# A change to a kernel

A Trainium2 kernel in raw Bass. Each change is traced through the code before it is run; then its result is given, and at the end why.

## The inputs

From the reference program:

~~~python
kernel_name = 'mk_xattn_ffn_d1_seqx_r8_4426e5'
~~~

The reference program's inputs, by name, type and shape:

~~~text
x: float32 [64, 128, 128]
ctx_1024: float32 [64, 120, 128]
mask_BxS2_bf0: bool [64, 120]
L0_xattn_Wq: float32 [128, 128]
L0_xattn_bq: float32 [128]
L0_xattn_Wk: float32 [128, 128]
L0_xattn_bk: float32 [128]
L0_xattn_Wv: float32 [128, 128]
L0_xattn_bv: float32 [128]
L0_xattn_Wo: float32 [128, 128]
L0_xattn_bo: float32 [128]
L0_ffn_Wr: float32 [8, 128]
L0_ffn_W1: float32 [8, 128, 512]
L0_ffn_b1: float32 [8, 512]
L0_ffn_W2: float32 [8, 512, 128]
L0_ffn_b2: float32 [8, 128]
~~~

## The kernel

This version passes the check below. Parts that the changes do not touch are left out, as marked.

~~~python
from contextlib import ExitStack
import concourse.bass as bass
from concourse import mybir
F32 = mybir.dt.float32
F32R = mybir.dt.float32r
U32 = mybir.dt.uint32
I32 = mybir.dt.int32
BF16 = mybir.dt.bfloat16
ALU = mybir.AluOpType
ACT = mybir.ActivationFunctionType
AX = mybir.AxisListType
P = 128
MASKED = -float(2**100)
EPS = 1e-5
class At:
    def __init__(self, pair, parity):
        self.pair, self.parity = pair, parity
# ... lines 18 to 20 left out
    def count(self, each, more=0):
        return self.pair * (2 * each) + (self.parity * each + more)
    def uses(self, each, more=0):
        return self.pair * each + (each + more)
def moe_attention(nc, x, ctx, mask, Wq, bq, Wk, bk, Wv, bv, Wo, bo, Wr, W1, b1, W2, b2, out):
    B, S, D = x.shape
    KL = ctx.shape[1]
    E, _, HID = W1.shape
# ... lines 29 to 37 stand in the diff
    NTOK = B * S
    TN = TB // P
    NT = (2 * NTOK + E * (TB - 1)) // TB
    REGION = NTOK + TB
    SPARE = E * REGION
    ROW = D + 4
    NOWHERE = 1 << 20
    NQ = B // TN
    SCALE = float(DH) ** -0.5
    N2 = 2 * S
    K2 = 2 * KL
    KW = 256
    with ExitStack() as st:
        sb = lambda name, shape, dt=F32: st.enter_context(nc.sbuf_tensor(name, shape, dt))
        sem = lambda name: st.enter_context(nc.semaphore(name))
        two = lambda name: [sem(f"{name}{k}") for k in range(2)]
        xres = sb("xres", [P, B, D])
        x2s = sb("x2s", [P, N2])
        ctxin = [sb(f"ctxin{k}", [KL, 2, D]) for k in range(2)]
        xn = [sb(f"xn{k}", [P, 2, D]) for k in range(2)]
        rows = [sb(f"rows{k}", [P, 2, 2, ROW]) for k in range(2)]
# ... lines 59 to 67 stand in the diff
        pt_all = [sb(f"pt{k}", [P, J, S]) for k in range(NP)]
        pt = [p[0:KL] for p in pt_all]
        mx = sb("mx", [P, 2, G, J])
        negm = [sb(f"negm{k}", [J * G * 2, 2, S], F32R) for k in range(2)]
        ots = [sb(f"ots{k}", [P, G, S]) for k in range(2)]
        rden = sb("rden", [P, G, J])
        on = sb("on", [P, H, DH])
# ... lines 75 to 88 stand in the diff
        ident = sb("ident", [P, P])
        wrT = sb("wrT", [P, E])
        wrraw = sb("wrraw", [E, D])
# ... lines 92 to 109 left out
        before = sb("before", [P, E], BF16)
# ... lines 111 to 135 left out
        bsb = sb("bsb", [P, E, HC + 1])
        wsp = sb("wsp", [P, 2, 2, HID], F32R)
        hid = sb("hid", [P, 2, HID])
        braw = hid[0:E * (HC + 1), 0, 0:P]
        b1tile = [sb(f"b1tile{k}", [P, HC]) for k in range(2)]
        b2tile = [sb(f"b2tile{k}", [P, 1]) for k in range(2)]
        idt = [sb(f"idt{k}", [P, TN], I32) for k in range(2)]
        idn = [sb(f"idn{k}", [P, TN], I32) for k in range(2)]
# ... lines 144 to 153 stand in the diff
        NY = 4
        wflat = flat(wsp, "p k w n").bitcast(F32).rearrange("p (k b d) -> p k b d", k=NY, b=TN)
        yin = [pt_all, [wflat[:, k] for k in range(NY)]]
        bank = [st.enter_context(nc.psum_tensor(f"bank{k}", [P, 512], F32)) for k in range(8)]
        wide = bank[0:3]
        scores = bank[3:5]
        heads = bank[5]
        small = bank[6:8]
        ysum = (bank[5], bank[7])
# ... lines 163 to 168 stand in the diff
        wr_T, prep2 = sem("wr_T"), sem("prep2")
# ... lines 170 to 177 stand in the diff
        ot_taken, ott_full, rc_done, on_done = sem("ot_taken"), sem("ott_full"), sem("rc_done"), sem("on_done")
        ont_full, ont_taken, wo_full, x1_done = sem("ont_full"), sem("ont_taken"), sem("wo_full"), sem("x1_done")
        x2t_full, x2t_taken, rl_full, rl_taken = sem("x2t_full"), sem("x2t_taken"), sem("rl_full"), sem("rl_taken")
        top_max, top_sub, top_exp, top_chain, routed = (sem(k) for k in ("top_max", "top_sub", "top_exp", "top_chain", "routed"))
        pos_full, pos_taken, pos_chain, pos_done, hot_done, kept = (
            sem(k) for k in ("pos_full", "pos_taken", "pos_chain", "pos_done", "hot_done", "kept"))
        scat, rows2, ids_done = two("scat"), sem("rows2"), sem("ids_done")
        zrow_done, spare_done, b_in = sem("zrow_done"), sem("spare_done"), sem("b_in")
        wraw_in, wsplit, wsave = sem("wraw_in"), sem("wsplit"), sem("wsave")
        cnt_full, tables, tail_done = sem("cnt_full"), sem("tables"), sem("tail_done")
        x_tile, w1_tile, w2_tile, y_out = two("x_tile"), two("w1_tile"), two("w2_tile"), two("y_out")
        xt_full, xt_hi, xt_lo, id_done, idn_done = (sem(k) for k in ("xt_full", "xt_hi", "xt_lo", "id_done", "idn_done"))
        h_full, h_hi, h_val, h_lo = sem("h_full"), sem("h_hi"), sem("h_val"), sem("h_lo")
        yt_full, yt_taken, yr_full, yr_taken = sem("yt_full"), sem("yt_taken"), sem("yr_full"), sem("yr_taken")
        y_in, fin_a, fin_b = [sem(f"y_in{k}") for k in range(4)], sem("fin_a"), sem("fin_b")
# ... lines 193 to 195 left out
        maskd = nc.dram_tensor("maskd", (B, KL), F32R, kind="Internal").ap()
        out_done = sem("out_done")
# ... lines 198 to 214 left out
        def alone(eng, semaphore, value):
            if not isinstance(value, int):
                value = eng.to_reg(value)
                eng.wait_ge(ident_done, 2)
            eng.wait_ge(semaphore, value)
# ... lines 220 to 223 left out
        def exists(s, back):
            return s is None or 0 <= s + back < NCH
        block = st.enter_context(nc.Block())
        @block.sync
        def _(sp):
            def load_x(c):
                sp.dma_start(xres[:, bass.ds(c.count(2), 2), :],
                             x[bass.ds(c.count(2), 2), :, :].rearrange("b s d -> s b d")).then_inc(x_in[c.parity], 16)
# ... lines 232 to 234 left out
            for k, b in enumerate((bq, bk)):
                sp.dma_start(brow[:, k, :], b.rearrange("(a n) -> a n", a=1).to_broadcast([2, D])).then_inc(w_in, 16)
            sp.dma_start(wrraw[:, :], Wr).then_inc(w_in, 16)
            sp.dma_start(masku[:, :], mask).then_inc(mask_in, 16)
            sp.dma_start(braw[0:E * HC, :], b1.rearrange("e (c p) -> (e c) p", p=P)).then_inc(b_in, 16)
            sp.dma_start(braw[E * HC:E * HC + E, :], b2).then_inc(b_in, 16)
            sp.dma_start(bvb[:, :], bv.rearrange("(a n) -> a n", a=1).to_broadcast([P, D])).then_inc(w_in2, 16)
            sp.dma_start(bob[:, :], bo.rearrange("(a n) -> a n", a=1).to_broadcast([P, D])).then_inc(w_in2, 16)
            def load_ctx(c):
                sp.dma_start(ctxin[c.parity][:, :, :],
                             ctx[bass.ds(c.count(2), 2), :, :].rearrange("b s d -> s b d")).then_inc(ctx_in[c.parity], 16)
# ... lines 246 to 249 left out
            sp.dma_start(maskd.bitcast(F32), maskf[:, :].bitcast(F32)).then_inc(mask_dram, 16)
            sp.wait_ge(mask_dram, 16)
            sp.wait_ge(zrow_done, 2)
            sp.dma_start(xd[SPARE:SPARE + TB, :].rearrange("(p n) w -> p n w", p=P), zrows[:, :, :]).then_inc(spare_done, 16)
            def slot(s, n):
                if n in WSLOTS:
                    e = WSLOTS[n]
                    if e >= 1:
                        sp.wait_ge(wsplit, 2 * e)
# ... lines 259 to 264 stand in the diff
                    load_x(s + 4)
# ... lines 266 to 299 stand in the diff
            slots(sp, slot)
            sp.wait_ge(tables, 1)
            for e in range(E):
                row = sp.value_load(tab_t[0:1, e:e + 1], min_val=0, max_val=SPARE - TB)
                sp.dma_start(xd[bass.ds(row, TB), :].rearrange("(p n) w -> p n w", p=P), zrows[:, :, :]).then_inc(tail_done, 16)
# ... lines 305 to 311 left out
            def step(t, n):
                ahead = range(0, 4) if n == -1 else (3,)
                for d in ahead:
                    if has(n, d - 1):
                        em = expert(t + (d - 1))
                    if has(n, d):
                        f = t + d
                        e = expert(f)
                        row = sp.value_load(tab_r[0:1, bass.ds(f.count(1), 1)], min_val=0, max_val=SPARE)
# ... lines 321 to 323 left out
                        sp.dma_start(xrow[f.parity][:, :, :],
                                     xd[bass.ds(row, TB), :].rearrange("(p n) w -> p n w", p=P)).then_inc(x_tile[f.parity], 16)
                        if third(n, d):
                            sp.wait_ge(h_full, f.count(HC, -HC))
                        sp.dma_start(wtile[f.parity][:, :, 0, :].bitcast(F32),
                                     wd.bitcast(F32)[bass.ds(e, 1)].rearrange("a p (k w n) -> (a p) k w n", k=2, w=2)[:, :, 0, :]).then_inc(w1_tile[f.parity], 16)
                    if has(n, d - 1):
# ... lines 331 to 333 left out
                        sp.dma_start(wtile[m.parity][:, :, 1, :].bitcast(F32),
                                     wd.bitcast(F32)[bass.ds(em, 1)].rearrange("a p (k w n) -> (a p) k w n", k=2, w=2)[:, :, 1, :]).then_inc(w2_tile[m.parity], 16)
                    if has(n, d):
                        if third(n, d):
                            sp.wait_ge(h_val, f.count(HC, -HC))
                        sp.dma_start(b1tile[f.parity][:, :], bsb[:, bass.ds(e, 1), 0:HC].rearrange("p a c -> p (a c)")).then_inc(w1_tile[f.parity], 16)
                    if has(n, d - 1):
                        if third(n, d - 1):
                            sp.wait_ge(yt_taken, m.count(1, -1))
                        sp.dma_start(b2tile[m.parity][:, :], bsb[:, bass.ds(em, 1), HC:HC + 1].rearrange("p a c -> p (a c)")).then_inc(w2_tile[m.parity], 16)
# ... lines 344 to 347 left out
            def load_y(k, q):
                for i in range(2):
                    sp.dma_start(yin[i][k][:, :, :],
                                 yd[bass.ds(q * TB + i * NTOK, TB), :].rearrange("(b t) d -> t b d", t=P)).then_inc(y_in[k], 16)
# ... lines 352 to 358 left out
        def _(pool):
            g = nc.gpsimd
            g.memset(ident[:, :], 0.0).then_inc(ident_done, 1)
            pool.wait_ge(ident_done, 1)
# ... lines 363 to 369 stand in the diff
            for k in range(2):
                g.memset(vs[k][:, :, :, DH:DH + 1], 1.0).then_inc(vs_zero, 1)
            g.memset(trif[:, :], 1.0).then_inc(kept, 1)
# ... lines 373 to 377 left out
            g.memset(zrows[:, :, D:D + 1].bitcast(I32), NOWHERE).then_inc(zrow_done, 1)
            for k in range(2):
                g.memset(rows[k][:, :, :, D:ROW], 0.0).then_inc(kept, 1)
            g.iota(eidx[:, :], [[1, E]], base=0, channel_multiplier=0, allow_small_or_imprecise_dtypes=True).then_inc(kept, 1)
            g.iota(region[:, :], [[REGION, E]], base=0, channel_multiplier=0, allow_small_or_imprecise_dtypes=True).then_inc(kept, 1)
            g.iota(idf[:, :], [[S, 2], [NTOK, 2]], base=0, channel_multiplier=1, allow_small_or_imprecise_dtypes=True).then_inc(kept, 1)
            g.iota(thr[:], [[0, E], [TB, NTOK // TB]], base=0, channel_multiplier=0, allow_small_or_imprecise_dtypes=True).then_inc(kept, 1)
            g.iota(tix[:], [[1, NT], [0, E]], base=0, channel_multiplier=0, allow_small_or_imprecise_dtypes=True).then_inc(kept, 1)
            pool.wait_ge(kept, 9)
            def slot(s, n):
                if exists(n, 2):
# ... lines 389 to 391 left out
                    alone(pool, lnx_done, c.count(1, 1))
                    for b in range(2):
                        xb = xres[:, bass.ds(c.count(2, b), 1), :]
                        last = g.tensor_tensor(xb, xb, bob[:, :].rearrange("p (a d) -> p a d", a=1), ALU.add)
                    last.then_inc(xbo_done, 1)
                if exists(n, 2):
# ... lines 398 to 404 stand in the diff
                if n in WSLOTS:
                    e = WSLOTS[n]
                    pool.wait_ge(wraw_in, 32 * (e + 1))
                    if e >= 1:
                        pool.wait_ge(wsave, 16 * e)
                    g.tensor_scalar(wsp[:, 0], hid[:], 1.0, 0.0, ALU.mult, ALU.add).then_inc(wsplit, 1)
                    pool.wait_ge(wsplit, 2 * e + 1)
                    g.tensor_tensor(wsp[:, 1], hid[:], wsp[:, 0], ALU.subtract).then_inc(wsplit, 1)
                if exists(n, -1):
# ... lines 414 to 416 left out
                    g.tensor_scalar(rw[:, :, 1, 0:D], rw[:, :, 0, 0:D], 1.0, 0.0, ALU.mult, ALU.add).then_inc(rows2, 1)
                    g.tensor_scalar(rw[:, :, :, D:D + 1].bitcast(I32).rearrange("p b k a -> p (b k a)"), idf[:, :], 1.0, 0.0, ALU.mult, ALU.add).then_inc(rows2, 1)
                    alone(pool, rows2, r.count(3, 2))
                    g.tensor_scalar(idf[:, :], idf[:, :], 1.0, float(N2), ALU.mult, ALU.add).then_inc(rows2, 1)
# ... lines 421 to 429 left out
            def keep_places(t, n, d):
# ... lines 431 to 435 left out
                g.tensor_copy(idt[f.parity][:, :], xrow[f.parity][:, :, D:D + 1].bitcast(I32).rearrange("p n a -> p (n a)")).then_inc(id_done, 1)
# ... lines 437 to 457 left out
        def _(dve):
            v = nc.vector
            chain = [0]
            def link(ins):
                chain[0] += 1
                ins.then_inc(dve_chain, 1)
                dve.wait_ge(dve_chain, chain[0])
            def put(ins):
                chain[0] += 1
                ins.then_inc(dve_chain, 1)
            def settle():
                dve.wait_ge(dve_chain, chain[0])
            def normalise(m, first):
                s, k = m
                src = small[0][:, :].rearrange("p (h r) -> p h r", h=H)
# ... lines 473 to 475 left out
                v.reciprocal(rden[:].rearrange("p g j -> p (g j)"), src[:, :, DH]).then_inc(rc_done, 1)
# ... lines 477 to 479 left out
                v.tensor_tensor(on[:], src[:, :, 0:DH],
                                rden[:].rearrange("p g (j a) -> p (g j) a", a=1).to_broadcast([P, H, DH]),
                                ALU.mult).then_inc(on_done, 1)
            def residual(m):
# ... lines 484 to 486 left out
                xb = xres[:, bass.ds(s.count(2, k), 1), :].rearrange("p a d -> p (a d)")
                v.tensor_tensor(xb, small[1][:, 0:D], xb, ALU.add).then_inc(x1_done, 1)
            def slot(s, n):
# ... lines 490 to 492 left out
                def lower_qk():
                    if not exists(n, 2):
# ... lines 495 to 507 stand in the diff
                        return
                    dve.wait_ge(ln_chain, (s + 3).count(LN, 3 + k))
                    if k == 0:
                        v.tensor_scalar(nve[:, :], ve[:, :], -0.5, None, ALU.mult)
                        last = v.tensor_scalar(vbits[:, :], ve[:, :].bitcast(I32), 1, None, ALU.logical_shift_right)
                    elif k == 1:
                        last = v.tensor_scalar(ys[0][:, :].bitcast(I32), vbits[:, :], -1.0, float(0x5F3759DF), ALU.mult, ALU.add)
                    elif k % 3 == 2:
                        last = v.tensor_tensor(yy[:, :], ys[(k - 2) // 3 % 2][:, :], ys[(k - 2) // 3 % 2][:, :], ALU.mult)
# ... lines 517 to 523 left out
                def route(k):
# ... lines 525 to 529 left out
                    elif k == 1:
                        dve.wait_ge(top_exp, r.count(1, 1))
                        v.tensor_reduce(tsum[:, :], tope[:], op=ALU.add, axis=AX.X).then_inc(top_chain, 1)
# ... lines 533 to 542 left out
                    elif k == 4:
                        dve.wait_ge(top_chain, r.count(6, 4))
                        v.tensor_tensor(rows[r.parity][:, :, :, D + 1], tope[:, :, 0:2],
                                        tinv[:].rearrange("p (b a) -> p b a", a=1).to_broadcast([P, 2, 2]),
                                        ALU.mult).then_inc(routed, 1)
# ... lines 548 to 585 left out
                def norm_x1():
                    if exists(n, -1):
# ... lines 588 to 591 left out
                        if exists(n, -3):
                            dve.wait_ge(scat[m.parity], m.uses(64, -64))
# ... lines 594 to 607 left out
                if exists(n, 3):
                    f = s + 3
                    dve.wait_ge(x_in[f.parity], f.uses(16))
# ... lines 611 to 623 left out
                if todo:
                    alone(dve, ln_chain, (s + 3).count(LN, 1))
                    for b, src in todo:
                        last = v.bn_aggr(mv[:, b, :], stats[:, b, :])
                    last.then_inc(ln_chain, 1)
                if todo:
                    dve.wait_ge(ln_chain, (s + 3).count(LN, 2))
                    v.tensor_scalar(ve[:, :], mv[:, :, 1], EPS, None, ALU.add).then_inc(ln_chain, 1)
                newton(0)
                newton(1)
                newton(2)
# ... lines 635 to 641 stand in the diff
                    if u < 4:
                        newton(2 * u + 3)
                    if u in (0, 7):
# ... lines 645 to 653 left out
                if exists(n, 1):
                    dve.wait_ge(nm_full, c.count(1, 1))
                    nsrc = small[0][0:J * G * 2, 0:S]
                    v.tensor_scalar(negm[k][:, 0, :], nsrc, -1.0, None, ALU.mult).then_inc(nm_split, 1)
                    dve.wait_ge(nm_split, c.count(2, 1))
                    v.scalar_tensor_tensor(negm[k][:, 1, :], nsrc, -1.0, negm[k][:, 0, :], ALU.mult, ALU.subtract).then_inc(nm_split, 1)
                if exists(n, -1):
# ... lines 661 to 671 left out
                    v.tensor_tensor(topd[:], top[:], top[:, :, 0:1].to_broadcast([P, 2, E]), ALU.subtract).then_inc(top_sub, 1)
# ... lines 673 to 675 left out
            put(v.memset(mv[:], 1.0))
            for k in range(2):
                put(v.memset(xcT[k][:, N2 + K2:N2 + KW], 0.0))
            link(v.memset(stats[:], 1.0))
            dve.wait_ge(ident_done, 2)
# ... lines 681 to 700 stand in the diff
            dve.wait_ge(w_in2, 32)
            dve.wait_ge(bo_done, 3)
            v.tensor_tensor(bob[:, :], bank[4][:, 0:D], bob[:, :], ALU.add).then_inc(bo_done, 1)
# ... lines 704 to 710 stand in the diff
            dve.wait_ge(wr_T, 2)
            put(v.tensor_copy(bsb[:, :, 0:HC], small[0][:, E:E + E * HC].rearrange("p (e c) -> p e c", e=E)))
            put(v.tensor_copy(bsb[:, :, HC:HC + 1], small[0][:, E + E * HC:2 * E + E * HC].rearrange("p (e a) -> p e a", a=1)))
            v.tensor_copy(wrT[:, :], small[0][:, 0:E]).then_inc(prep, 1)
            dve.wait_ge(kept, 9)
            put(v.tensor_copy(tri[:, :], trif[:, :]))
            put(v.memset(ones[:, :], 1.0))
            link(v.memset(before[:, :], 0.0))
# ... lines 719 to 736 left out
            v.tensor_tensor(tab_t[:, :], cnt[:, :], region[0:1, :], ALU.add).then_inc(tables, 1)
            def lower(t, c):
                dve.wait_ge(h_val, t.count(HC, c + 1))
                v.tensor_tensor(hhl[:, 1, c, :], hid[:, c % 2, :], hhl[:, 0, c, :], ALU.subtract).then_inc(h_lo, 1)
            def lower_x(t):
                dve.wait_ge(xt_hi, t.count(1, 1))
                v.tensor_tensor(xTl[t.parity], bank[4][:, :], xTh[t.parity], ALU.subtract).then_inc(xt_lo, 1)
            def step(t, n):
                if n == -1:
                    lower_x(t + 1)
                for c in range(HC):
# ... lines 748 to 751 left out
                    if c == 2 and has(n, -1):
                        p = t + -1
                        dve.wait_ge(yr_full, p.count(1, 1))
                        if third(n, -1):
                            dve.wait_ge(y_out[p.parity], p.uses(64, -64))
                        dve.wait_ge(idn_done, p.count(1, 1))
                        v.tensor_tensor(yrow[p.parity][:], bank[6][:, :].rearrange("p (n d) -> p n d", n=TN),
                                        shn[p.parity][:].rearrange("p (n a) -> p n a", a=1).to_broadcast([P, TN, D]), ALU.mult).then_inc(yr_taken, 1)
                if has(n, 0):
# ... lines 761 to 763 left out
                    v.tensor_scalar(yT[:, :], ysum[t.parity][:, :], b2tile[t.parity][:, 0:1], None, ALU.add).then_inc(yt_taken, 1)
            tiles(dve, step)
            def combine(k, it):
                q = it * NY + k
                dve.wait_ge(y_in[k], it * 32 + 32)
                for i, done in enumerate((fin_a, fin_b)):
# ... lines 770 to 772 left out
                    v.tensor_tensor(xb, yin[i][k][:, :, :], xb, ALU.add).then_inc(done, 1)
# ... lines 774 to 777 left out
        def _(act):
            a = nc.scalar
            act.wait_ge(w_in, 7 * 16)
            for raw, halves in ((1, wk2), (0, wq2)):
# ... lines 782 to 793 stand in the diff
                    if t >= NP or n != 0:
                        act.wait_ge(pv_done, s.count(8, t - NP + 1))
                    a.activation(pt[t % NP][:].rearrange("p j q -> p (j q)"), scores[t % 2][0:KL, :], ACT.Exp,
# ... lines 797 to 802 stand in the diff
                    if t < 7:
# ... lines 804 to 813 stand in the diff
                        act.wait_ge(v_full, c.count(1, 1))
                        if n is None or n >= 1:
                            act.wait_ge(pv_done, s.count(8))
                        a.activation(vs[c.parity][:, :, :, 0:DH].rearrange("p b h d -> p (b h) d"),
                                     small[0][0:KL, 0:2 * D].rearrange("p (b h d) -> p (b h) d", b=2, h=H), ACT.Copy).then_inc(v_taken, 1)
                    if t == 2 and exists(n, 2):
                        f = s + 2
                        act.wait_ge(tx_full, f.count(1, 1))
                        if n is None or n >= 0:
                            act.wait_ge(hl_done, s.count(1, 1))
                            act.wait_ge(v_full, s.count(1, 1))
                        a.activation(xcT[f.parity][:, 0:N2 + K2], small[1][:, 0:N2 + K2], ACT.Copy).then_inc(tx_taken, 1)
                    if t == 6 and exists(n, 0):
                        take_on(s, 0)
                    if t == 6 and exists(n, -1):
# ... lines 829 to 831 left out
                        a.activation(x2s[:, :], small[0][:, 0:N2], ACT.Copy).then_inc(x2t_taken, 1)
# ... lines 833 to 837 left out
            def take_heads(s, b, n):
# ... lines 839 to 841 left out
                a.activation(ots[b][:].rearrange("p g q -> p (g q)"), heads[:, :], ACT.Copy).then_inc(ot_taken, 1)
            def take_on(s, k):
# ... lines 844 to 848 left out
                a.activation(onT[:, :], small[1][:, 0:S], ACT.Copy).then_inc(ont_taken, 1)
            slots(act, slot)
            def upper_x(t, n, d):
                f = t + d
                act.wait_ge(xt_full, f.count(1, 1))
                if third(n, d):
                    act.wait_ge(h_full, f.count(HC, -HC))
                a.activation(xTh[f.parity], bank[4][:, :], ACT.Copy).then_inc(xt_hi, 1)
            def step(t, n):
# ... lines 858 to 860 left out
                for c in range(HC):
                    if has(n, 1):
                        if c == 0:
                            act.wait_ge(w1_tile[f.parity], f.uses(32))
                        bias = b1tile[f.parity][:, c:c + 1]
                        act.wait_ge(h_full, f.count(HC, c + 1))
                        a.activation(hhl[:, 0, c, :], bank[c][:, :], ACT.Gelu, bias=bias).then_inc(h_hi, 1)
                        if c >= 2 or n != -1:
                            act.wait_ge(h_lo, f.count(HC, c - 1))
                        a.activation(hid[:, c % 2, :], bank[c][:, :], ACT.Gelu, bias=bias).then_inc(h_val, 1)
# ... lines 871 to 873 left out
            with act.Fori(0, NQ) as q:
                act.wait_ge(fin_b, q + 1)
                act.dma_start(out[bass.ds(q * TN, TN), :, :].rearrange("b s d -> s b d"),
                              xres[:, bass.ds(q * TN, TN), :]).then_inc(out_done, 16)
            act.wait_ge(out_done, 16 * NQ)
        @block.tensor
        def _(pe):
            t_ = nc.tensor
            pe.wait_ge(ident_done, 2)
            pe.wait_ge(w_in, 7 * 16)
            pe.wait_ge(b_in, 32)
            t_.transpose(small[0][:, 0:E], wrraw[:, :], ident[0:E, 0:E]).then_inc(wr_T, 1)
            nb = E * (HC + 1)
            t_.transpose(small[0][:, E:E + nb], braw[:, :], ident[0:nb, 0:nb]).then_inc(wr_T, 1)
            pe.wait_ge(w_in2, 32)
# ... lines 889 to 921 stand in the diff
                elif n != -1:
                    pe.wait_ge(on_done, (c + -1).count(2))
                for b in range(2):
                    last = t_.matmul(small[0][0:KL, b * D:(b + 1) * D],
                                     xcT[c.parity][:, N2 + b * KL:N2 + (b + 1) * KL], wraw[:, 2, :], start=True, stop=True)
                last.then_inc(v_full, 1)
            def turn_heads(s, k):
                pe.wait_ge(ot_taken, s.count(2, k + 1))
                for g in range(G):
                    last = t_.transpose(small[0][:, g * P:(g + 1) * P], ots[k % 2][:, g, :], ident[:, :])
                last.then_inc(ott_full, 1)
            def turn_on(s, k):
                pe.wait_ge(on_done, s.count(2, k + 1))
                t_.transpose(small[1][:, 0:S], on[:].rearrange("p h d -> p (h d)"), ident[:, :]).then_inc(ont_full, 1)
# ... lines 936 to 958 stand in the diff
                if g == 0 and not (n == 0 and b == 0):
                    pe.wait_ge(ot_taken, s.count(2, b))
                for j in range(J):
                    last = t_.matmul(heads[R * j:R * j + R, g * S:(g + 1) * S], vs[s.parity][:, b, G * g + j, :],
                                     pt[t % NP][:, j, :], start=True, stop=True, tile_position=(0, R * j))
# ... lines 964 to 975 stand in the diff
                    turn_on(s, -1)
                if exists(n, 0):
                    by_key(s, 0, n)
                    by_key(s, 1, n)
                if exists(n, -1):
                    project_out(s, -1)
                for t in range(8):
                    if exists(n, 0):
# ... lines 984 to 991 stand in the diff
                        pe.wait_ge(ctx_in[f.parity], f.uses(16))
                        if exists(n, -1):
                            pe.wait_ge(x1_done, s.count(2, 0))
                        elif n != -2:
                            pe.wait_ge(tx_taken, n + 2)
                        for b in range(2):
                            t_.transpose(small[1][:, b * S:(b + 1) * S], xn[f.parity][:, b, :], ident[:, :])
# ... lines 999 to 1008 stand in the diff
                            pe.wait_ge(tx_taken, s.count(1, 3))
                        else:
                            pe.wait_ge(x1_done, s.count(2, 0) if exists(n, -1) else 2 * NCH)
# ... lines 1012 to 1014 left out
                        for b in range(2):
                            dst = small[1][:, 16 + b * E:16 + (b + 1) * E]
                            t_.matmul(dst, tri[:, :], taken[:, b, :], start=True, stop=False)
# ... lines 1018 to 1041 left out
                    if exists(n, 1) and t == 7:
                        pe.wait_ge(w_free, c.count(8, 8))
# ... lines 1044 to 1049 left out
                        t_.transpose(small[0][0:J * G * 2, 0:S], mx[:].rearrange("p b g j -> p (b g j)"), ident[:, :]).then_inc(nm_full, 1)
# ... lines 1051 to 1132 left out
~~~

## The check

Each version is built for the chip and then run in the instruction-level simulator with its race detector on. The run must end, and the outputs must be finite and agree with the reference within bounds. A version can fail by a data race, a semaphore race, a deadlock, NaN or inf, wrong values, a read of memory that it has not written, or a refusal by the build. The simulator fills memory that was never written with NaN and refuses most reads of bytes that still belong to an earlier tile. The race detector takes semaphore waits and drains, with what follows from them, as order. Queue order serves between TensorE's matmuls and transposes, except in the row-tile case below; on another engine it does not order a compute instruction's write after an earlier compute instruction's read, whatever the distance. It also counts as data races, when nothing orders them, two engines on one PSUM bank and 32-partition quadrant, reads included; two matmuls from different row tiles of one tiling mode into one bank and quadrant; and two Pool instructions in which different Q7 cores both read or both write the same 16 partitions, the cores being counted from each operand's start partition. A wait on an engine's compute instruction covers its earlier compute instructions. Most reads of SBUF or PSUM bytes last written under another tensor's name are refused, padding included.

## Change 1, to the kernel above

~~~diff
--- before.py
+++ after.py
@@ -29,9 +29,8 @@
     H, DH = 16, 8
     G, J = 4, 4
     R = 32
-    MSK, MHI, MLO = 31, 3, 7
-    KIND = 4
-    UNITS, PROJ = 9, 5
+    MHI, MLO, MSK = 24, 25, 26
+    BQ = (1, 2, 0, 1, 2, 0, 1, 0)
     NCH = B // 2
     HC = HID // P
     TB = 512
@@ -59,9 +58,11 @@
         xcT = [sb(f"xcT{k}", [P, N2 + KW]) for k in range(2)]
         xcTh = [sb(f"xcTh{k}", [P, N2 + KW], F32R) for k in range(2)]
         xcTl = [sb(f"xcTl{k}", [P, N2 + KW], F32R) for k in range(2)]
-        comp = sb("comp", [P, 4, KW], F32R)
-        dense = [sb(f"dense{k}", [P, G, 2, KW], F32R) for k in range(2)]
-        blk = [sb(f"blk{k}", [P, G, J, 2, KW], F32R) for k in range(2)]
+        comp = [sb(f"comp{k}", [P, N2 + KW], F32R) for k in ("hi", "lo")]
+        qs = [sb(f"qs{k}", [P, 2, G, S], F32R) for k in range(2)]
+        ks = [sb(f"ks{k}", [P, G, K2], F32R) for k in range(2)]
+        qb = [sb(f"qb{k}", [P, 2, G, J, S], F32R) for k in range(2)]
+        kb = [sb(f"kb{k}", [P, G, J, K2], F32R) for k in range(2)]
         vs_all = [sb(f"vs{k}", [P, 2, H, R]) for k in range(2)]
         vs = [v[0:KL] for v in vs_all]
         NP = 4
@@ -75,14 +76,18 @@
         onT = sb("onT", [P, S])
         wq2 = [sb(f"wq{k}", [P, D], F32R) for k in ("hi", "lo")]
         wk2 = [sb(f"wk{k}", [P, D], F32R) for k in ("hi", "lo")]
+        selq = [sb(f"selq{k}", [P, G, J, R], F32R) for k in ("hi", "lo")]
+        selk = [sb(f"selk{k}", [P, G, J, R], F32R) for k in ("hi", "lo")]
         wraw = sb("wraw", [P, 4, D])
         brow = sb("brow", [2, 2, D])
         augw = sb("augw", [2, D], F32R)
-        aug = [sb(f"aug{k}", [P, D], F32R) for k in "qk"]
+        bias = [sb(f"bias{k}", [P, D], F32R) for k in "qk"]
+        augk = sb("augk", [P, J, R], F32R)
+        augx = [sb(f"augx{k}", [P, KW], F32R) for k in range(2)]
         ones2 = sb("ones2", [P, N2], F32R)
         masku = sb("masku", [B, KL], mask.dtype)
         maskf = sb("maskf", [B, KL], F32R)
-        rowsel = [sb(f"rowsel{k}", [P, 1]) for k in "qk"]
+        qcol = sb("qcol", [P, 1])
         bvb = sb("bvb", [P, D])
         bvT = sb("bvT", [P, P])
         bob = sb("bob", [P, D])
@@ -144,10 +149,10 @@
         sht = [sb(f"sht{k}", [P, TN]) for k in range(2)]
         shn = [sb(f"shn{k}", [P, TN]) for k in range(2)]
         flat = lambda t, spec: t[:].rearrange(f"{spec} -> p ({spec[2:]})")
-        kflat = [blk[k][:].rearrange("p g j w n -> p (g j w n)") for k in range(2)]
+        kflat = [flat(kb[k], "p g j n") for k in range(2)]
         wtile = [kflat[k][:, 0:4 * HID].rearrange("p (k w n) -> p k w n", k=2, w=2) for k in range(2)]
         xTh, xTl = ([kflat[k][:, 4 * HID + i * TB:4 * HID + (i + 1) * TB] for k in range(2)] for i in range(2))
-        hhl = kflat[0][:, 4 * HID + 2 * TB:4 * HID + 2 * TB + 2 * HC * TB].rearrange("p (k c t) -> p k c t", k=2, c=HC)
+        hhl = flat(qb[0], "p b g j q").rearrange("p (k c t) -> p k c t", k=2, c=HC)
         xrow = [rows[k][:].rearrange("p a b w -> p (a b) w") for k in range(2)]
         yT = flat(ots[0], "p g q")
         yrow = [vs_all[0][:, k].rearrange("p h r -> p (h r)").rearrange("p (n d) -> p n d", n=TN) for k in range(2)]
@@ -163,6 +168,7 @@
         w_in, w_in2 = sem("w_in"), sem("w_in2")
         x_in, ctx_in = two("x_in"), two("ctx_in")
         mask_in, mask_f, mask_dram = sem("mask_in"), sem("mask_f"), sem("mask_dram")
+        mask_row = two("mask_row")
         ident_done, pool_done, bo_done = sem("ident_done"), sem("pool_done"), sem("bo_done")
         wst_hi, vs_zero = sem("wst_hi"), sem("vs_zero")
         prep = sem("prep")
@@ -170,8 +176,9 @@
         lnx_done, ln2_done, ln_chain, dve_chain = sem("lnx_done"), sem("ln2_done"), sem("ln_chain"), sem("dve_chain")
         tx_full, tx_taken, hi_done, hl_done, xbo_done = (sem(k) for k in ("tx_full", "tx_taken", "hi_done", "hl_done", "xbo_done"))
         w_full, w_free = sem("w_full"), sem("w_free")
-        comp_hi, comp_lo, drow_set = sem("comp_hi"), sem("comp_lo"), sem("drow_set")
-        drow, blks, mrow = two("drow"), two("blks"), two("mrow")
+        comp_full, comp_hi, comp_lo = sem("comp_full"), sem("comp_hi"), sem("comp_lo")
+        unit_full, unit_free = sem("unit_full"), sem("unit_free")
+        qblk, kblk, mrow = two("qblk"), two("kblk"), two("mrow")
         v_full, v_taken = sem("v_full"), sem("v_taken")
         mx_done, nm_full, nm_split = sem("mx_done"), sem("nm_full"), sem("nm_split")
         b_full, exp_done, pv_done = sem("b_full"), sem("exp_done"), sem("pv_done")
@@ -259,6 +266,14 @@
                     sp.dma_start(hid[:, 0, :], W1[e]).then_inc(wraw_in, 16)
                     sp.dma_start(hid[:, 1, :].rearrange("p (c n) -> p c n", c=HC),
                                  W2[e].rearrange("(c p) n -> p c n", p=P)).then_inc(wraw_in, 16)
+                if exists(n, 2):
+                    c = s + 2
+                    if n is None or n >= 0:
+                        sp.wait_ge(unit_full, s.count(4, 2))
+                    if n is not None and n < 0:
+                        sp.wait_ge(prep, 1)
+                    sp.dma_start(augx[c.parity][2:3, 0:K2].bitcast(F32).rearrange("a (b k) -> a b k", b=2),
+                                 maskd.bitcast(F32)[bass.ds(c.count(2), 2), :].rearrange("(a b) k -> a b k", a=1)).then_inc(mask_row[c.parity], 16)
                 if exists(n, 4):
                     if exists(n, 2):
                         sp.wait_ge(lnx_done, s.count(1, 3))
@@ -266,34 +281,23 @@
                 if exists(n, 3) and (n is None or n >= -1):
                     sp.wait_ge(tx_full, s.count(1, 2))
                     load_ctx(s + 3)
-                if exists(n, 2):
-                    c = s + 2
-                    k = c.parity
-                    if n is None or n >= 0:
-                        sp.wait_ge(b_full, s.count(8, 8))
-                    else:
-                        sp.wait_ge(drow_set, 4)
-                    sp.dma_start(dense[k][MSK:P:R, :, 1, 0:K2].bitcast(F32),
-                                 maskd.bitcast(F32)[bass.ds(c.count(2), 2), :].rearrange("(a c b) k -> a c (b k)", a=1, c=1)
-                                 .to_broadcast([J, G, K2])).then_inc(drow[k], 16)
-                    sp.wait_ge(comp_lo, c.count(1, 1))
-                    for part, src in enumerate((comp[:, 1:4:2, :], comp[:, 1:3, :], comp[:, 0:4:3, :])):
-                        for g in range(G):
-                            sp.dma_start(dense[k][part:P:KIND, g].bitcast(F32),
-                                         src[R * g:R * g + R].bitcast(F32)).then_inc(drow[k], 16)
-                    sp.wait_ge(drow[k], c.uses(16 * (1 + 3 * G)))
-                    if n is not None and n < 0:
-                        sp.wait_ge(pool_done, 2)
-                    for j in range(J):
-                        sp.dma_start(blk[k][R * j:R * j + R, :, j].bitcast(F32).rearrange("p g w n -> p g (w n)"),
-                                     dense[k][R * j:R * j + R].bitcast(F32).rearrange("p g w n -> p g (w n)")).then_inc(blks[k], 16)
                 if exists(n, 1):
                     c = s + 1
+                    for ready, dense, blocks, done in ((2, ks, kb, kblk), (4, qs, qb, qblk)):
+                        sp.wait_ge(unit_free, c.count(4, ready))
+                        if n is not None and n < 1:
+                            sp.wait_ge(pool_done, 4)
+                        for j in range(J):
+                            src, dst = (x[c.parity][R * j:R * j + R] for x in (dense, blocks))
+                            if blocks is qb:
+                                src, dst = src.rearrange("p b g q -> p (b g) q"), dst.rearrange("p b g j q -> p (b g) j q")
+                            sp.dma_start(dst[:, :, j, :].bitcast(F32), src.bitcast(F32)).then_inc(done[c.parity], 16)
                     sp.wait_ge(nm_split, c.count(2, 2))
-                    for half, row in enumerate((MHI, MLO)):
-                        for b in range(2):
-                            sp.dma_start(blk[c.parity][row:row + 1, :, :, 0, b * S:(b + 1) * S].bitcast(F32).rearrange("a g j q -> a (g j) q"),
-                                         negm[c.parity][b * G * J:(b + 1) * G * J, half, :].bitcast(F32)).then_inc(mrow[c.parity], 16)
+                    sp.wait_ge(qblk[c.parity], c.uses(64))
+                    for half in range(2):
+                        row = MHI + half
+                        sp.dma_start(qb[c.parity][row:row + 1].rearrange("a b g j q -> a (b g j) q").bitcast(F32),
+                                     negm[c.parity][:, half, :].bitcast(F32)).then_inc(mrow[c.parity], 16)
                 if n in WSLOTS:
                     sp.wait_ge(wsplit, 2 * (WSLOTS[n] + 1))
                     sp.dma_start(wd[WSLOTS[n]].bitcast(F32), wsp[:].rearrange("p k w n -> p (k w n)").bitcast(F32)).then_inc(wsave, 16)
@@ -363,7 +367,8 @@
             g.affine_select(out=ident[:, :], in_=ident[:, :], compare_op=ALU.not_equal, fill=1.0, base=0,
                             pattern=[[-1, P]], channel_multiplier=1).then_inc(ident_done, 1)
             for k in range(2):
-                g.memset(blk[k][:].bitcast(F32), 0.0).then_inc(pool_done, 1)
+                g.memset(kb[k][:, :, :, :].bitcast(F32), 0.0).then_inc(pool_done, 1)
+                g.memset(qb[k][:].bitcast(F32), 0.0).then_inc(pool_done, 1)
             for k in range(2):
                 g.memset(vs[k][:], 0.0).then_inc(vs_zero, 1)
             pool.wait_ge(vs_zero, 2)
@@ -398,7 +403,7 @@
                     k = c.parity
                     pool.wait_ge(tx_taken, c.count(1, 1))
                     if n is None or n >= 0:
-                        alone(pool, w_full, s.count(UNITS, 1))
+                        alone(pool, comp_full, s.count(1, 1))
                     g.tensor_scalar(xcTh[k][:, :], xcT[k][:, :], 1.0, 0.0, ALU.mult, ALU.add).then_inc(hi_done, 1)
                     alone(pool, hi_done, c.count(1, 1))
                     g.tensor_tensor(xcTl[k][:, :], xcT[k][:, :], xcTh[k][:, :], ALU.subtract).then_inc(hl_done, 1)
@@ -495,13 +500,13 @@
                         return
                     f = s + 2
                     dve.wait_ge(comp_hi, f.count(1, 1))
-                    v.tensor_tensor(comp[:, 0:4:2, :], wide[PROJ % 3][:, :].rearrange("p (w n) -> p w n", w=2),
-                                    comp[:, 1:4:2, :], ALU.subtract).then_inc(comp_lo, 1)
+                    if n != -2:
+                        dve.wait_ge(unit_full, c.count(4, 4))
+                    v.tensor_tensor(comp[1][:, :], wide[2][:, :], comp[0][:, :], ALU.subtract).then_inc(comp_lo, 1)
                 def best(u):
                     b, gg = divmod(u, G)
-                    i = u + (u >= PROJ)
-                    dve.wait_ge(w_full, c.count(UNITS, u + 2 + (u >= PROJ and exists(n, 2))))
-                    v.tensor_reduce(mx[:, b, gg, :], wide[i % 3][:, 0:J * KL].rearrange("p (j k) -> p j k", j=J),
+                    dve.wait_ge(w_full, c.count(8, u + 1))
+                    v.tensor_reduce(mx[:, b, gg, :], wide[BQ[u]][:, 0:J * KL].rearrange("p (j k) -> p j k", j=J),
                                     op=ALU.max, axis=AX.X).then_inc(w_free, 1)
                 def newton(k):
                     if not todo:
@@ -635,7 +640,7 @@
                 if exists(n, 1) and (n is None or n >= 0):
                     dve.wait_ge(nm_full, c.count(1))
                 for u in range(8):
-                    if u == PROJ:
+                    if u == 7:
                         lower_qk()
                     if exists(n, 1):
                         best(u)
@@ -681,20 +686,20 @@
             slot(At(-2, 1), -3)
             dve.wait_ge(mask_in, 16)
             v.tensor_copy(maskf[:, :], masku[:, :]).then_inc(mask_f, 1)
-            put(v.memset(ones2[:].bitcast(F32), 0.0))
-            for k in range(2):
-                put(v.memset(aug[k][:].bitcast(F32), 0.0))
+            for t in (ones2, *bias, augk, *selq, *selk, augx[0], augx[1]):
+                put(v.memset(t[:].bitcast(F32), 0.0))
+            dve.wait_ge(ident_done, 2)
+            put(v.tensor_reduce(qcol[:, :], ident[:, MSK:P:R], op=ALU.add, axis=AX.X))
             settle()
             put(v.memset(ones2[0:2, :].bitcast(F32), 1.0))
             for k in range(2):
-                put(v.memset(dense[k][:].bitcast(F32), 1.0))
-            dve.wait_ge(ident_done, 2)
-            put(v.tensor_reduce(rowsel[0][:, :], ident[:, MSK:P:R], op=ALU.add, axis=AX.X))
-            put(v.tensor_reduce(rowsel[1][:, :], ident[:, KIND - 1:P:KIND], op=ALU.add, axis=AX.X))
-            settle()
-            for k in range(2):
-                v.tensor_scalar(dense[k][:, :, 0], dense[k][:, :, 0].bitcast(F32), rowsel[0][:, 0:1], MASKED, ALU.mult, ALU.mult).then_inc(drow_set, 1)
-                v.tensor_scalar(dense[k][:, :, 1], dense[k][:, :, 1].bitcast(F32), rowsel[1][:, 0:1], None, ALU.mult).then_inc(drow_set, 1)
+                put(v.memset(augx[k][0:3, :].bitcast(F32), 1.0))
+            wide_rows = ident[:, :].rearrange("p (g j d) -> p g j d", g=G, j=J)
+            for select, kinds in zip((*selq, *selk), ((0, 1), (2,), (0, 2), (1,))):
+                for kind in kinds:
+                    put(v.tensor_copy(select[:, :, :, DH * kind:DH * kind + DH], wide_rows))
+            put(v.tensor_copy(augk[0:3, :, MHI:MLO + 1], ident[0:3, 0:1].rearrange("p (j r) -> p j r", j=1).to_broadcast([3, J, 2])))
+            put(v.tensor_scalar(augk[0:3, :, MSK:MSK + 1], ident[0:3, 2:3].rearrange("p (j r) -> p j r", j=1).to_broadcast([3, J, 1]), MASKED, None, ALU.mult))
             dve.wait_ge(w_in, 7 * 16)
             dve.wait_ge(bo_done, 1)
             v.tensor_copy(bvT[:, :], bank[3][:, 0:P]).then_inc(bo_done, 1)
@@ -704,7 +709,7 @@
             settle()
             for k in range(2):
                 link(v.tensor_scalar(augw[:, :], brow[:, k, :], ident[0:2, 1:2], None, ALU.mult))
-                link(v.tensor_tensor(aug[k][0:2, :], brow[:, k, :], augw[:, :], ALU.subtract))
+                link(v.tensor_tensor(bias[k][0:2, :], brow[:, k, :], augw[:, :], ALU.subtract))
             for k, (raw, halves) in enumerate(((1, wk2), (0, wq2))):
                 dve.wait_ge(wst_hi, k + 1)
                 put(v.tensor_tensor(halves[1][:, :], wraw[:, raw, :], halves[0][:, :], ALU.subtract))
@@ -782,12 +787,19 @@
                 a.activation(halves[0][:, :], wraw[:, raw, :], ACT.Copy).then_inc(wst_hi, 1)
             def upper_qk(s, n):
                 f = s + 2
-                if n == -2:
-                    act.wait_ge(w_full, 1)
+                act.wait_ge(comp_full, f.count(1, 1))
+                if n != -2:
+                    act.wait_ge(unit_full, (s + 1).count(4, 4))
+                a.activation(comp[0][:, :], wide[2][:, :], ACT.Copy).then_inc(comp_hi, 1)
+            def rows_out(c, u, n):
+                act.wait_ge(unit_full, c.count(4, u + 1))
+                gs = slice(2 * (u % 2), 2 * (u % 2) + 2)
+                src = wide[u % 3][:, :].rearrange("p (g n) -> p g n", g=2)
+                if u < 2:
+                    a.activation(ks[c.parity][:, gs, :], src[:, :, 0:K2], ACT.Copy).then_inc(unit_free, 1)
                 else:
-                    act.wait_ge(w_full, (s + 1).count(UNITS, PROJ + 2))
-                    act.wait_ge(drow[1 - f.parity], (s + 1).uses(16 * (1 + 3 * G)))
-                a.activation(comp[:, 1:4:2, :], wide[PROJ % 3][:, :].rearrange("p (w n) -> p w n", w=2), ACT.Copy).then_inc(comp_hi, 1)
+                    a.activation(qs[c.parity][:, :, gs, :], src.rearrange("p g (b q) -> p b g q", b=2), ACT.Identity,
+                                 bias=qcol[:, 0:1]).then_inc(unit_free, 1)
             def exponentials(s, t, n):
                 if exists(n, 0):
                     act.wait_ge(b_full, s.count(8, t + 1))
@@ -797,6 +809,9 @@
                                  scale=SCALE).then_inc(exp_done, 1)
             def slot(s, n):
                 c = s + 1
+                if exists(n, 1):
+                    rows_out(c, 0, n)
+                    rows_out(c, 1, n)
                 if exists(n, -1):
                     take_on(s, -1)
                 for t in range(8):
@@ -804,10 +819,12 @@
                         exponentials(s, t, n)
                     if t == 6:
                         exponentials(s, 7, n)
+                    if t in (1, 2) and exists(n, 1):
+                        rows_out(c, t + 1, n)
+                    if t == 5 and exists(n, 2):
+                        upper_qk(s, n)
                     if t == 4 and exists(n, 0):
                         take_heads(s, 0, n)
-                    if t == 4 and exists(n, 2):
-                        upper_qk(s, n)
                     if t == 2 and exists(n, 1):
                         if n == -1:
                             act.wait_ge(vs_zero, 4)
@@ -889,33 +906,39 @@
             t_.transpose(bank[3][:, 0:P], bvb[:, :], ident[:, :]).then_inc(bo_done, 1)
             pe.wait_ge(bo_done, 2)
             t_.matmul(bank[4][:, 0:D], bvT[:, :], wraw[:, 3, :], start=True, stop=True).then_inc(bo_done, 1)
-            def unit_free(s, i, n):
-                if i >= 3:
-                    if i - 3 != PROJ:
-                        pe.wait_ge(w_free, (s + 1).count(2 * G, i - 2 - (i - 3 > PROJ)))
-                    elif exists(n, 2):
-                        pe.wait_ge(comp_lo, s.count(1, 3))
-                    else:
-                        pe.wait_ge(w_free, (s + 1).count(2 * G, i - 5))
-                elif n != -1:
-                    pe.wait_ge(w_free, s.count(2 * G, i + 6))
-                elif i == PROJ % 3:
-                    pe.wait_ge(comp_lo, 1)
             def project(s, n):
                 f = s + 2
                 k = f.parity
                 if n == -2:
                     pe.wait_ge(prep, 1)
                 else:
-                    unit_free(s, PROJ, n)
+                    pe.wait_ge(w_free, (s + 1).count(8, 5))
                 pe.wait_ge(hl_done, f.count(1, 1))
-                for (hi, lo), cols, bias in ((wq2, slice(0, N2), aug[0]), (wk2, slice(N2, N2 + KW), aug[1])):
-                    dst = wide[PROJ % 3][:, cols]
+                for (hi, lo), cols, add in ((wq2, slice(0, N2), bias[0]), (wk2, slice(N2, N2 + KW), bias[1])):
+                    dst = wide[2][:, cols]
                     t_.matmul(dst, hi[:, :], xcTh[k][:, cols], start=True, stop=False)
                     t_.matmul(dst, hi[:, :], xcTl[k][:, cols], start=False, stop=False)
                     t_.matmul(dst, lo[:, :], xcTh[k][:, cols], start=False, stop=False)
-                    last = t_.matmul(dst, bias[:, :], ones2[:, :], start=False, stop=True)
-                last.then_inc(w_full, 1)
+                    last = t_.matmul(dst, add[:, :], ones2[:, :], start=False, stop=True)
+                last.then_inc(comp_full, 1)
+            def spread(c, u, n):
+                if u == 0:
+                    pe.wait_ge(comp_lo, c.count(1, 1))
+                    pe.wait_ge(mask_row[c.parity], c.uses(16))
+                    if n != -1:
+                        pe.wait_ge(w_free, c.count(8))
+                if u == 3:
+                    pe.wait_ge(unit_free, c.count(4, 1))
+                halves, cols = ((selk, slice(N2, N2 + KW)), (selq, slice(0, N2)))[u // 2]
+                for gg in range(2):
+                    g = 2 * (u % 2) + gg
+                    dst = wide[u % 3][:, gg * KW:(gg + 1) * KW]
+                    hi, lo = (w[:, g].rearrange("p j r -> p (j r)") for w in halves)
+                    t_.matmul(dst, hi, comp[0][:, cols], start=True, stop=False)
+                    last = t_.matmul(dst, lo, comp[1][:, cols], start=False, stop=u >= 2)
+                    if u < 2:
+                        last = t_.matmul(dst, augk[:].rearrange("p j r -> p (j r)"), augx[c.parity][:, :], start=False, stop=True)
+                last.then_inc(unit_full, 1)
             def values(c, n):
                 if n == 0:
                     pe.wait_ge(nm_split, 2)
@@ -936,23 +959,24 @@
             def project_out(s, k):
                 pe.wait_ge(ont_taken, s.count(2, k + 1))
                 t_.matmul(small[1][:, 0:D], onT[:, :], wraw[:, 3, :], start=True, stop=True).then_inc(wo_full, 1)
-            def by_query(s, u, n):
-                c = s + 1
+            def by_query(c, u, n):
                 b, g = divmod(u, G)
-                i = u + (u >= PROJ)
                 if u == 0:
-                    pe.wait_ge(blks[c.parity], c.uses(64))
-                unit_free(s, i, n)
-                t_.matmul(wide[i % 3][:, 0:J * KL].rearrange("p (j k) -> p j k", j=J), dense[c.parity][:, g, 0, b * S:(b + 1) * S],
-                          blk[c.parity][:, g, :, 1, b * KL:(b + 1) * KL], start=True, stop=True).then_inc(w_full, 1)
+                    pe.wait_ge(kblk[c.parity], c.uses(64))
+                if u < 3:
+                    pe.wait_ge(unit_free, c.count(4, u + 2))
+                else:
+                    pe.wait_ge(w_free, c.count(8, u - (2 if u < 7 else 1)))
+                t_.matmul(wide[BQ[u]][:, 0:J * KL].rearrange("p (j k) -> p j k", j=J), qs[c.parity][:, b, g, :],
+                          kb[c.parity][:, g, :, b * KL:(b + 1) * KL], start=True, stop=True).then_inc(w_full, 1)
             def by_key(s, t, n):
                 b, g = divmod(t, G)
                 if t == 0:
-                    pe.wait_ge(mrow[s.parity], s.uses(64))
+                    pe.wait_ge(mrow[s.parity], s.uses(32))
                 if n != 0 or t >= 2:
                     pe.wait_ge(exp_done, s.count(8, t - 1))
-                t_.matmul(scores[t % 2][0:KL, :].rearrange("p (j q) -> p j q", j=J), dense[s.parity][:, g, 1, b * KL:(b + 1) * KL],
-                          blk[s.parity][:, g, :, 0, b * S:(b + 1) * S], start=True, stop=True).then_inc(b_full, 1)
+                t_.matmul(scores[t % 2][0:KL, :].rearrange("p (j q) -> p j q", j=J), ks[s.parity][:, g, b * KL:(b + 1) * KL],
+                          qb[s.parity][:, b, g, :, :], start=True, stop=True).then_inc(b_full, 1)
             def weigh(s, t, n):
                 b, g = divmod(t, G)
                 pe.wait_ge(exp_done, s.count(8, t + 1))
@@ -964,12 +988,16 @@
                 last.then_inc(pv_done, 1)
             def slot(s, n):
                 c = s + 1
+                if exists(n, 1):
+                    spread(c, 0, n)
                 if exists(n, -1):
                     if n == NCH:
                         pe.wait_ge(x2t_taken, NCH - 1)
                     else:
                         pe.wait_ge(nm_split, s.count(2, 2))
                     turn_heads(s, -1)
+                if exists(n, 1):
+                    spread(c, 1, n)
                 if exists(n, -1):
                     if exists(n, -2):
                         pe.wait_ge(rl_taken, s.count(1, -1))
@@ -984,8 +1012,10 @@
                         weigh(s, t, n)
                         if t < 6:
                             by_key(s, t + 2, n)
-                    if exists(n, 1) and t == 1:
-                        values(c, n)
+                    if exists(n, 1) and t in (0, 1):
+                        spread(c, t + 2, n)
+                        if t == 1:
+                            values(c, n)
                     if exists(n, 2) and t == 1:
                         f = s + 2
                         pe.wait_ge(lnx_done, f.count(1, 1))
@@ -999,10 +1029,10 @@
                         for b in range(2):
                             last = t_.transpose(small[1][:, N2 + b * KL:N2 + (b + 1) * KL], ctxin[f.parity][:, b, :], ident[0:KL, 0:KL])
                         last.then_inc(tx_full, 1)
-                    if exists(n, 1) and t >= 2:
-                        for u in ((0, 1), (2, 3), (4,), (5, 6), (7,), ())[t - 2]:
-                            by_query(s, u, n)
-                    if exists(n, 2) and t == 4:
+                    if exists(n, 1) and 2 <= t < 7:
+                        for u in ((0, 1), (2, 3), (4, 5), (6,), (7,))[t - 2]:
+                            by_query(c, u, n)
+                    if exists(n, 2) and t == 5:
                         project(s, n)
                     if exists(n, -2) and t == 2:
                         if exists(n, 2):
~~~

### Trace

1. Hunks in order.
 - Constants: MHI, MLO, MSK become 24, 25, 26. BQ=(1,2,0,1,2,0,1,0) gives the bank for each `by_query`.
 - Buffers: `comp` is split in two. `dense`/`blk` become `qs`, `ks`, `qb`, `kb`. New are `selq`, `selk`, `bias`, `augk`, `augx`, `qcol`.
 - Aliases: `kflat` moves to `kb`, `hhl` to `qb[0]`.
 - Semaphores: `mask_row`, `comp_full`, `unit_full`, `unit_free`, `qblk`, `kblk`.
 - SP: mask row into `augx`, block DMAs, negm rows into `qb`.
 - Pool: four memsets; the `xcTh` wait moves to `comp_full`.
 - DVE: `lower_qk` at u=7, `best` on BQ, new preparation.
 - ACT: `upper_qk` at t=5, `rows_out` 0 to 3.
 - PE: `project` into `wide[2]`, `spread` 0 to 3, new waits in `by_query` and `by_key`.

2. Values. `selq` hi carries kinds 0 and 1 and lo carries kind 2. `selk` hi carries 0 and 2 and lo carries 1. The product is qh·kh + qh·kl + ql·kh. `augk` row 0 is 1 at columns 24 and 25, and row 2 is MASKED at column 26. `augx` row 0 is 1 and row 2 is the mask, so `ks` has ones at 24/25 and the mask at 26. `qcol` sums `ident[:, 26:128:32]`, giving 1 at partitions 26, 58, 90, 122. Rows 24/25 of `qb` hold negm for every j. In `by_query` the rows 24/25 of `qs` are zero. The arithmetic closes.

3. Space and views. `hhl` needs 2·HC·512 elements and `qb[0]` has 2·4·4·128=4096, which fits HC=4. Then `wtile` plus the x halves need 2048+1024=3072 elements of 16·K2, which fits exactly at KL=96. KL's own line is not printed. At KL=96, removed bytes are 4096+16384+65536+1024=87040 and added are 4096+8192+6144+32768+24576+8192+1024+512+2048=87552, a growth of about 0.5 KiB. The total cannot be formed.

4. DVE preparation. The memsets of `selq`, `augk`, `augx` and `bias` are followed by `settle()`, then by the partial writes. PE reads them after `prep`, and SP writes `augx` after `sp.wait_ge(prep, 1)`; both waits cover earlier DVE instructions. ACT reads `qcol` after `unit_full`, which follows PE's `prep` wait. Closed.

5. Wide banks. `project` uses bank 2 after w_free 8m+5, which covers u=4, the last user. `spread` 0 waits for `comp_lo` and, past the first chunk, w_free 8m. `spread` 3 reuses bank 0 after unit_free 1. `by_query` u=0,1,2 use banks 1,2,0, last read by `rows_out` 1,2,3, hence unit_free 2,3,4. For u=3..6 the waits are w_free 1,2,3,4, matching prior users 0,1,2,3. For u=7 the wait is 6, matching prior user u=5. The two groups of a `spread` bank run one after the other, so the second start clears bits of a finished group only. Bank reuse closes.

6. The wait in `by_query` was chosen by bank. Does it also cover the operand? u=0 reads `qs[c.parity][:, 0, 0, :]`. That is written by `rows_out(c, 2, n)`, where gs = 0:2, whose increment is unit_free 4m+3. u=0 waits only for `c.count(4, u + 2)` = 4m+2, the increment of `rows_out(c, 1)`. u=1 (g=1) waits 4m+3, and u=2 and u=3 have 4m+4, so only u=0 is short.

7. Can another wait supply it in a middle slot? At t=2 with `exists(n, 0)`, PE first runs `weigh(s, 2, n)`, waiting exp_done 8m+3. ACT issues `rows_out(c, 2)` at t=1, before `exponentials(s, 2)`, and the check says a wait on an engine's compute instruction covers its earlier compute instructions. Those slots close.

8. The slot n=-1, c = chunk 0. `exists(n, 0)` is false, so neither `weigh` nor `by_key` runs. PE does: `spread(c,0)` (comp_lo 1, mask_row 16), `spread(c,1)`, `spread(c,2)` at t=0, and at t=1 `spread(c,3)` with unit_free 1. `values` takes neither branch at n=-1. The transposes for chunk 1 wait lnx_done, ctx_in and tx_taken 1; that last increment comes from ACT's slot n=-2. At t=2 `by_query(c, 0)` waits kblk 64 and unit_free 2.

9. Does kblk carry the order indirectly? SP issues the `kb` DMAs after `sp.wait_ge(unit_free, c.count(4, 2))`, value 2, and pool_done 4. The wait for 4 comes after those DMAs and guards only `qb`. The earlier SP waits of that slot (prep, lnx_done, tx_full 1) name nothing after `rows_out(c, 2)`. So no path leads from ACT's write of `qs[0][:, :, 0:2, :]` to PE's read of `qs[0][:, 0, 0, :]`. The DMA's latency of about 2 µs probably makes the data right in time, but latency is not order.

10. Buffer reuse. ACT writes `ks` and `qs` of a parity after `unit_full`, behind PE's `by_key` of the same parity, which had waited `mrow` and hence `qblk`. `kb` and `qb` are overwritten after unit_free 2 and 4 of c, which follow the PE reads of c-2. `augx` waits unit_full 4m+2 of the same parity. `comp` is rewritten after unit_full 4(m+1), the last `spread` of the chunk m that it holds, on both ACT and DVE. `mrow` counts 2·16=32 per use and follows `qblk` 64. All close.

11. Deadlock. `lower_qk` at u=7 needs `comp_hi`, from `upper_qk` at t=5, from `project` at t=5, which needs five `best` results, already issued. `rows_out` 1 needs `spread` 1 after `turn_heads`, and `take_on` comes later on both sides. No cycle appears in the printed lines.

12. Weighing. Values, bank reuse and progress close. What remains is the first chunk's u=0: a PE read of `qs` with a wait one increment short and no other path. No slot but n=-1 lacks cover, and that slot always runs. The forecast is a data race in SBUF between ACT's `rows_out(c, 2)` and PE's first `by_query`.

Verdict before the run: it fails with a data race (chance of passing: 17 in 100).

### Result

The version failed with a data race.

~~~text
RaceCondition: Single-core race (core 0)
READ(qs0) without proper synchronization with prior op WRITE(qs0) which is Activation instruction #7, but this READ is only synchronized with Activation instructions through #6.
Prior Instruction I-3881 : ACT Activation wait:S[unit_full]>=3 out=[dt.float32r@qs0_set:[[1024, 128], [512, 2], [1, 256]]] in=[dt.float32@bank2_set:[[512, 128], [128, 2], [256, 2], [1, 128]], dt.float32@qcol_set:[[1, 128], [1, 1]], 1, 0] func=ActivationFunctionType.Identity  update:S[unit_free]++1
Current Instruction I-4853 :  PE Matmult wait:S[unit_free]>=2 out=[dt.float32@bank1_set:[[512, 128], [1, 480]]] in=[dt.float32r@kb0_set:[[3840, 128], [240, 4], [1, 120]], dt.float32r@qs0_set:[[1024, 128], [1, 128]]] start_tensor_calc=True stop_tensor_calc=True tile_size=(128, 128) tile_position=(0, 0)  update:S[w_full]++1
~~~

## Trying a fix

Steps 6, 8 and 9 found this. `WRITE(qs0)`, Activation #7, is the first chunk's `rows_out(c, 2)`. The matmul reading `qs0` into `bank1` is `by_query` u=0, whose `unit_free` >= 2 reaches only #6. Its wait must be at least 3; u=1 and u=2 already wait enough.

~~~diff
--- before.py
+++ after.py
@@ -965,5 +965,5 @@
                     pe.wait_ge(kblk[c.parity], c.uses(64))
                 if u < 3:
-                    pe.wait_ge(unit_free, c.count(4, u + 2))
+                    pe.wait_ge(unit_free, c.count(4, max(u + 2, 3)))
                 else:
                     pe.wait_ge(w_free, c.count(8, u - (2 if u < 7 else 1)))
~~~

The waits of u=0, 1, 2 become 3, 3, 4 per chunk, covering both each bank's last reader and each `qs` half; u=3 follows the wait for 4. `rows_out(c, 2)` needs only `spread` 2, which PE issues at t=0, so no cycle arises. No count or buffer changes. The remaining risk is a second fault hidden by this one, likely in left-out lines around the moved aliases. Chance of passing: 84 in 100.

The patched version passed the check.

The pass confirms the raised wait; the patched version was not run on a chip. It cures the fault and gives up only the chance for u=0 to start before `rows_out(c, 2)`. The forecast's "needs only `spread` 2" is too narrow: in middle slots ACT also passes `exponentials(s, 1, n)` first, still without a cycle. No other place needs mending.

## Why change 1 failed

The rule is that engines are ordered only through semaphores, so a wait has to cover the operand as well as the bank. It rests on the check's wording and on the Trainium skill's architecture overview, which calls unsynced access to the same memory a real hazard. Before the change, u=0 waited for `blks`, whose DMAs followed SP's wait on `drow`, and that covered `dense` too.

On a chip nothing guarantees the order either. The DMA cost of about 2 µs in `kblk` likely hides the race, so actual harm is unclear (not run).

The trace in hindsight. The forecast was right. Step 6 decided it by testing the bank wait against the operand, and steps 7 to 9 found that only slot n=-1 lacks cover.

Step 3 adds correctly for KL=96, but nothing printed gives that value, so its growth of about 0.5 KiB is not this kernel's. Its sentence "KL's own line is not printed" is false: `KL = ctx.shape[1]` is printed. The message prints 3840 elements per partition for `kb0` and a step of 240, so K2=240 and KL=120. Then `kb` takes 30720 bytes and `ks` 7680. By the step's own list, added is 95232 against 87040 removed, a growth of 8192 bytes. The patched version passed, so space is settled. That pass also settles, for the simulator and this run's inputs, what steps 2, 5, 10 and 11 conclude on arithmetic, bank and buffer reuse and progress.

To carry over. When one semaphore count guards a matmul's output bank and its operands, compute the count each needs and take the larger, unless another wait already covers one of them in every slot. Check the first pipeline slot separately, since waits from neighbouring stages may be absent there.
